# A change to a kernel

A Trainium2 kernel in raw Bass. Each change is traced through the code before it is run; then its result is given, and at the end why.

## The inputs

From the reference program:

~~~python
kernel_name = 'mk_decoder_postln_d1_seqx_r4_0fdf3f'
~~~

The reference program's inputs, by name, type and shape:

~~~text
x: float32 [8, 512, 256]
ctx_512: float32 [8, 1024, 128]
L0_attn_W_qkv: float32 [256, 3072]
L0_attn_RF: float32 [16, 64, 64]
L0_attn_W_out: float32 [1024, 256]
L0_attn_b_out: float32 [256]
L0_xattn_Wk: float32 [256, 256]
L0_xattn_bk: float32 [256]
L0_xattn_Wq: float32 [256, 256]
L0_xattn_bq: float32 [256]
L0_xattn_Wv: float32 [256, 256]
L0_xattn_bv: float32 [256]
L0_xattn_Wck: float32 [128, 256]
L0_xattn_bck: float32 [256]
L0_xattn_Wcq: float32 [256, 256]
L0_xattn_bcq: float32 [256]
L0_xattn_Wcv: float32 [128, 256]
L0_xattn_bcv: float32 [256]
L0_xattn_Wp: float32 [256, 256]
L0_xattn_bp: float32 [256]
L0_ffn_gate_w: float32 [8, 256]
L0_ffn_gate_b: float32 [8]
L0_ffn_w1: float32 [8, 1024, 256]
L0_ffn_b1: float32 [8, 1024]
L0_ffn_w2: float32 [8, 256, 1024]
L0_ffn_b2: float32 [8, 256]
~~~

## The kernel

This version passes the check below. Parts that the changes do not touch are left out, as marked.

~~~python
import numpy as np
import concourse.bass as bass
from concourse import mybir
from contextlib import ExitStack
F32 = mybir.dt.float32
F32R = mybir.dt.float32r
BF16 = mybir.dt.bfloat16
I32 = mybir.dt.int32
U32 = mybir.dt.uint32
ALU = mybir.AluOpType
ACT = mybir.ActivationFunctionType
AX = mybir.AxisListType
P = 128
B, T, C = 8, 512, 256
NT = T // P
KC = C // P
LH, LD = 16, 64
LR = LH * LD
NPAIR = LH // 2
QUAD = 32
NQ = P // QUAD
XH, XD = 16, 16
TC_, CC = 1024, 128
NTC = TC_ // P
E, HID = 8, 1024
NHC = HID // P
LN_EPS = 1e-5
STAB = 1e-6
SCALE = float(1.0 / np.sqrt(XD))
NEG = -1e30
LOWEST = -3.0e38
ROWS = 2 * XD
MAXROW = 1
MCOLS = 2 * 2 * NT
ZW = 32
HG = 2
HP = P // HG
VW = XD + 1
RW = XD + 1
JOBS = [
    ("g0", "A", 0, ("rank",)), ("ksum", "D", 1, ("kf2",)), ("norm", "D", 2, ("gate",)), ("g1", "A", 3, ("kf3",)),
    ("bc0", "D", 0, ("g0",)), ("bc1", "D", 1, ("ksum",)), ("kc0", "A", 2, ("norm",)), ("kv", "A", 3, ("g1",)),
    ("bc2", "D", 0, ("bc0",)), ("bc3", "D", 1, ("bc1",)), ("m0", "A", 2, ("kc0",)), ("m1", "A", 3, ("kv",)),
    ("attn0", "D", 0, ("bc2",)), ("attn1", "D", 1, ("bc3",)), ("vc0", "A", 2, ("m0",)), ("vc1", "A", 3, ("m1",)),
    ("kc1", "A", 0, ("attn0",)), ("x1a", "A", 1, ("attn1",)), ("x1b", "D", 1, ("attn1",)), ("qc0", "D", 2, ("vc0",)), ("q0", "A", 3, ("vc1",)),
    ("k0", "D", 0, ("kc1",)), ("v", "A", 2, ("qc0",)), ("qc1", "A", 3, ("q0",)), ("q1", "A", 3, ("q0",)),
    ("k1", "A", 2, ("v",)), ("qf0", "A", 3, ("qc1", "q1")), ("qf1", "A", 2, ("k1",)),
    ("qf2", "A", 2, ()), ("yT", "A", 3, ()), ("proj0", "D", 0, ()), ("proj1", "D", 0, ()), ("qf3", "A", 1, ()),
    ("kf0", "A", 2, ("qf2",)), ("kf1", "A", 3, ("yT",)), ("x2T", "A", 0, ("proj0", "proj1")), ("gate", "D", 2, ("kf0",)),
    ("kf2", "A", 1, ("qf3",)), ("rank", "D", 0, ("x2T",)), ("kf3", "A", 3, ("kf1",))]
NQF = 4
NJ = len(JOBS)
JN = {name: n for n, (name, _, _, _) in enumerate(JOBS)}
WHO = {name: who for name, who, _, _ in JOBS}
SLOT = {name: slot for name, _, slot, _ in JOBS}
FORMER = {name: former for name, _, _, former in JOBS}
HALF = {"x1a": 0, "x1b": 1, "qc1": 0, "q1": 1, "proj0": 0, "proj1": 1}
ACT_AT = {name: sum(who == "A" for _, who, _, _ in JOBS[:n + 1]) for name, n in JN.items()}
DVE_AT = {name: sum(who == "D" for _, who, _, _ in JOBS[:n + 1]) for name, n in JN.items()}
N_ACT, N_DVE = ACT_AT["kf3"], DVE_AT["kf3"]
STAGED = ("kc0", "kc1", "qc0", "q0", "k0", "qc1", "q1", "k1")
HB = 2
PAIRS = XH // HB
SLOTS = 4
LEAD = SLOTS - 1
BANK = 512
LOAD = 2 * 16
LANDED = {p: 2 * LOAD * (p // SLOTS + 1) for p in range(PAIRS)}
EACH = 2 * LOAD * (PAIRS // SLOTS)
MAX_SELF = [[(3, 0)], [(2, 0), (0, 384)], [(1, 0)]]
EXP_SELF = [[(0, 0)], [(1, 0), (3, 384)], [(2, 0)]]
NSELF = len(EXP_SELF)
NU = NSELF + NTC
E_COLS = [512, 512, 256] + [BANK] * NTC
NMU = 2 * NT + len(MAX_SELF)
MBANKS = 3
MAXES = NMU * HB
ERING = 4
AHEAD = 10
ROW_AFTER = 4
FIRST_ROW = 2
BEHIND = 3
LATER = 2
SWAP = (0, 1)
def head_half(j, a):
    half = a ^ SWAP[j % 4 // 2]
    return slice(half * LD, (half + 1) * LD)
FIRST_PARTS = [("v", 1, 3), ("qc1", 0, 3), ("q1", 0, 3), ("k1", 0, 3),
               ("qf0", 0, 4), ("qf0", 1, 4), ("qf1", 0, 4), ("qf1", 1, 3)]
PARTS = {"v": 2, "qf0": 2, "qf1": 2, "qf2": 2, "qf3": 2, "kf2": 2}
def heads_order():
    maxima = []
    for p in range(PAIRS):
        maxima += [("max", p, m) for m in range(MAXES)]
    for p in range(PAIRS):
        at = maxima.index(("max", p, MAXES - 1)) + 1 + (FIRST_ROW if p == 0 else ROW_AFTER if p + 1 < PAIRS else 0)
        maxima.insert(at, ("row", p, 0))
    def take(count):
        taken = []
        while maxima and (count or maxima[0][0] == "row"):
            count -= maxima[0][0] == "max"
            taken.append(maxima.pop(0))
        return taken
    order = []
    for name, part, count in FIRST_PARTS:
        order += take(count)
        order.append(("part", name, part))
    order += take(MAXES + AHEAD - sum(count for _, _, count in FIRST_PARTS))
    turns, held = [], []
    steps = PAIRS * NU
    for k in range(steps + BEHIND):
        if k < steps:
            order.append(("exp", *divmod(k, NU)))
        order += take(HB)
        kept = order[-1][0] == "keep" or order[-1 - HB][0] == "keep" or order[-1 - HB - 1][0] == "keep"
        if k >= BEHIND:
            held.append(k - BEHIND)
        if held and held[0] % NU == 0 and held[0] and kept and k + 1 < steps + BEHIND:
            continue
        for m in held:
            order.append(("weigh", *divmod(m, NU)))
            if m % NU == 0 and turns:
                order.append(turns.pop())
            if m % NU == NU - 1:
                order.append(("keep", m // NU, 0))
                turns.append(("turn", m // NU, 0))
        held = []
    assert not maxima
    return order + [("part", "qf2", 0)] + turns + [("part", "qf2", 1)]
ORDER = heads_order()
def reciprocals_later():
    order = [e for e in ORDER if e[0] in ("max", "turn")]
    for p in range(PAIRS - 1):
        at = order.index(("turn", p, 0))
        order.insert(min(at + 1 + LATER, order.index(("turn", p + 1, 0))), order[at])
        del order[at]
    return order
DVE_ORDER = reciprocals_later()
RING = [e for e in ORDER if e[0] in ("max", "row", "turn")]
RING_AT = {e: n for n, e in enumerate(RING)}
NRING, NRED = len(RING), sum(e[0] == "max" for e in RING) + 1
LAST_TURN = ("turn", PAIRS - 1, 0)
RED_AT = {e: sum(f[0] == "max" or f == LAST_TURN for f in RING[:n + 1]) for n, e in enumerate(RING)}
NEXP = PAIRS * NU
TILE = 128
TH = TILE // P
NTILE = (B * T + E * (TILE - 1)) // TILE
assert NTILE % 2 == 1
MORE = T // TILE
CR = C + 1
E_STEPS = 30
NOBODY = float(1 << 20)
BLANKS = 3
GROUP = 512 // TILE
assert NTILE * TILE >= B * T + E * (TILE - 1) - (TILE - 1)
def decoder(nc, x, xT, ctxT, wqkT, wv_l, rf, w_out, b_out, wk, bk, wq, bq, wv, bv, wck, bck, wcq, bcq,
            wcv, bcv, wp, bp, gate_wT, gate_b, w1T, b1p, w2T, b2, ident_d, mask_qk, mask_kq, sel_d, fold_d,
            tri_d, iota_d, number_d, out, nb=B):
    xs = nc.dram_tensor("xs", [NTILE, TILE, CR], F32, kind="Internal").ap()
    ctx = ExitStack()
    with ctx:
        ident = ctx.enter_context(nc.sbuf_tensor("ident", [P, P], F32))
        eid = ctx.enter_context(nc.sbuf_tensor("eid", [P, NTILE], I32))
        s_moved = ctx.enter_context(nc.semaphore("s_moved"))
        s_w2 = ctx.enter_context(nc.semaphore("s_w2"))
        s_w = [ctx.enter_context(nc.semaphore(f"s_w{i}")) for i in range(2)]
        b1s = [ctx.enter_context(nc.sbuf_tensor(f"b1s{i}", [P, NHC], F32)) for i in range(2)]
        with nc.sbuf_tensor("w2s", [P, E * NHC * C], F32) as w2s, \
                nc.sbuf_tensor("w1s0", [P, KC, HID], F32) as w1s0, nc.sbuf_tensor("w1s1", [P, KC, HID], F32) as w1s1:
            pass
        w1s = [w1s0, w1s1]
        attentions(nc, x, xT, ctxT, wqkT, wv_l, rf, w_out, b_out, wk, bk, wq, bq, wv, bv, wck, bck,
                   wcq, bcq, wcv, bcv, wp, bp, gate_wT, gate_b, w2T, ident_d, mask_qk, mask_kq, sel_d, fold_d,
                   tri_d, iota_d, number_d, ident, eid, w2s, w1s, b1s, w1T, b1p, s_moved, s_w2, s_w, xs, nb)
        experts(nc, ident, eid, w2s, w1s, b1s, s_moved, s_w2, s_w, xs, w1T, b1p, b2, out)
def attentions(nc, x, xT, ctxT, wqkT, wv_l, rf, w_out, b_out, wk, bk, wq, bq, wv, bv, wck, bck,
               wcq, bcq, wcv, bcv, wp, bp, gate_wT, gate_b, w2T, ident_d, mask_qk, mask_kq, sel_d, fold_d,
               tri_d, iota_d, number_d, ident, eid, w2s, w1s, b1s, w1T, b1p, s_moved, s_w2, s_w, xs, nb):
    ctx = ExitStack()
    with ctx:
        def sb(name, shape, dt=F32):
            return ctx.enter_context(nc.sbuf_tensor(name, shape, dt))
        def sem(name):
            return ctx.enter_context(nc.semaphore(name))
        hk = [sb(f"hk{i}", [P, T + TC_]) for i in range(SLOTS)]
        hq = [sb(f"hq{i}", [P, 2 * T]) for i in range(SLOTS)]
        va = sb("va", [P, NT, XH, VW])
        mrow = [sb(f"mrow{i}", [MCOLS, P]) for i in range(2)]
        mpad = [sb(f"mpad{i}", [P, MCOLS]) for i in range(2)]
        zt = sb("zt", [P, 2 * NT * HB, VW])
        wq_s = sb("wq_s", [P, KC, C])
        wk_s = sb("wk_s", [P, KC, C])
        wcq_s = sb("wcq_s", [P, KC, C])
        wv_s = sb("wv_s", [P, KC, C])
        with nc.sbuf_tensor("den", [P, T], F32) as den, nc.sbuf_tensor("rhi", [P, T], F32R) as rhi, \
                nc.sbuf_tensor("rT", [P, T], F32R) as rT, nc.sbuf_tensor("ahead_c", [P, 912], F32), \
                nc.sbuf_tensor("big_c", [P, 4 * LR], F32) as big_c:
            pass
        es = sb("es", [P, ERING, HB * BANK])
        vca = sb("vca", [P, NTC, XH, VW])
        sb("behind_c", [P, 272])
        big_a = sb("big_a", [P, NPAIR * T])
        with nc.sbuf_tensor("big_b", [P, NT * LR], F32) as big_b:
            pass
        stage = {"kc": sb("stage_kc", [P, KC, TC_]), "qc": sb("stage_qc", [P, KC, T]),
                 "q": sb("stage_q", [P, KC, T]), "k": sb("stage_k", [P, KC, T])}
        causal = sb("causal", [P, NT * P], BF16)
        sel = sb("sel", [P, NPAIR, P], F32R)
        lowrow = sb("lowrow", [P, 1])
        rowno = sb("rowno", [P, 1], I32)
        rowin = sb("rowin", [P, 1], I32)
        onescol = sb("onescol", [P, 1])
        wqf = sb("wqf", [P, KC, LR])
        wkf = sb("wkf", [P, KC, LR])
        wvl = sb("wvl", [P, KC, LR])
        wo = sb("wo", [P, NPAIR, C])
        wp_s = sb("wp_s", [P, KC, C])
        wck_s = sb("wck_s", [P, C])
        wcv_s = sb("wcv_s", [P, C])
        gw_s = sb("gw_s", [P, KC, E])
        bias_c = sb("bias_c", [P, 4, KC])
        bo_bc = sb("bo_bc", [P, C])
        bp_bc = sb("bp_bc", [P, C])
        bv_c = sb("bv_c", [P, 2, KC])
        gb_bc = sb("gb_bc", [P, E])
        rank8 = sb("rank8", [P, E])
        x_s = sb("x_s", [P, NT, C])
        xT_s = sb("xT_s", [P, KC, T])
        ctxT_s = sb("ctxT_s", [P, TC_])
        phiq = big_a[:].rearrange("p (j t) -> p j t", j=NPAIR)
        phik = big_b[:].rearrange("p (i r) -> p i r", i=NT)
        rfbd = big_a[:, 0:NPAIR * P].rearrange("p (j r) -> p j r", j=NPAIR)
        wqkT_s = big_b[:].rearrange("p (j c) -> p j c", j=2 * NPAIR)
        g_s = big_c[:, 0:KC * LR].rearrange("p (k r) -> p k r", k=KC)
        m_s = big_c[:, KC * LR:KC * LR + NPAIR * C].rearrange("p (j c) -> p j c", j=NPAIR)
        sel_f = big_c[:, 0:NPAIR * P].rearrange("p (j r) -> p j r", j=NPAIR)
        kvh = sb("kvh", [P, NPAIR, LD])
        ksbd = sb("ksbd", [P, NPAIR * QUAD + 4])
        xb = sb("xb", [P, NT, C])
        r_s = sb("r_s", [P, NT, C])
        stats = sb("stats", [P, NT, 6])
        mv = sb("mv", [P, 4, NT])
        nwt = sb("nwt", [P, 5, NT])
        nwi = sb("nwi", [P, 2, NT], I32)
        x1 = sb("x1", [P, NT, CR])
        x1T = sb("x1T", [P, KC, T])
        craw = [sb(f"craw{i}", [P, NT, HB, 2]) for i in range(2)]
        zk = sb("zk", [P, 2, T // 2])
        rec = sb("rec", [P, 2 * NT * HB])
        yn = sb("yn", [P, 2 * NT * HB, XD])
        y_s = sb("y_s", [P, NT, C])
        psum01 = y_s[:].rearrange("p i c -> p (i c)")
        psum23 = r_s[:].rearrange("p i c -> p (i c)")
        yT_s = g_s[:, :, 0:T]
        lg = sb("lg", [P, NT, E])
        lmax = sb("lmax", [P, NT])
        lw = sb("lw", [P, NT, E])
        tri = sb("tri", [P, P], BF16)
        ones = sb("ones", [P, P], BF16)
        onehot = sb("onehot", [P, NT, E], BF16)
        iota = sb("iota", [P, B * NT])
        number = sb("number", [P, B * NT])
        upto = sb("upto", [P, NTILE])
        full_at = sb("full_at", [P, MORE])
        below = sb("below", [P, E + 1, E])
        ranked = sb("ranked", [P, (NT + 1) * E])
        place = sb("place", [P, E])
        room = sb("room", [P, E])
        over = sb("over", [P, E])
        more = sb("more", [P, E, MORE])
        fresh = sb("fresh", [P, E])
        prior = sb("prior", [P, E + 1, E])
        first = sb("first", [P, E + 1])
        used = sb("used", [P, 1])
        anew = sb("anew", [P, E])
        apart = sb("apart", [P, E])
        where = sb("where", [P, NT, E])
        slotf = sb("slotf", [P, NT])
        slot = sb("slot", [P, NT], U32)
        begun = kvh[:].rearrange("p j r -> p (j r)")[:, 0:NTILE * E].rearrange("p (t e) -> p t e", e=E)
        owner = sb("owner", [P, NTILE])
        newer = sb("newer", [P, NTILE])
        known = sb("known", [P, NTILE])
        ps = [ctx.enter_context(nc.psum_tensor(f"ps{i}", [P, 2 * BANK], F32)) for i in range(4)]
        eslot = [ps[2], ps[3]]
        mbank = [ps[0][:, 0:BANK], ps[0][:, BANK:2 * BANK], ps[1][:, 0:BANK]]
        zbank = ps[1][:, BANK:2 * BANK]
        s_const = sem("s_const")
        s_wqk = [sem(f"s_wqk{n}") for n in range(4)]
        s_zrf = sem("s_zrf")
        s_rf = sem("s_rf")
        s_sel = sem("s_sel")
        s_zsel = sem("s_zsel")
        s_rows = sem("s_rows")
        s_setup = sem("s_setup")
        s_wprod = sem("s_wprod")
        s_x = sem("s_x")
        s_ctx = sem("s_ctx")
        s_early = sem("s_early")
        s_minus = sem("s_minus")
        s_relu = sem("s_relu")
        s_fold = sem("s_fold")
        s_tile = sem("s_tile")
        s_act = sem("s_act")
        s_dve = sem("s_dve")
        s_dstep = sem("s_dstep")
        s_xb = sem("s_xb")
        s_ln = sem("s_ln")
        s_cross = [sem(f"s_cross{i}") for i in range(SLOTS)]
        s_self = [sem(f"s_self{i}") for i in range(SLOTS)]
        s_ring = sem("s_ring")
        s_red = sem("s_red")
        s_max = sem("s_max")
        s_turned = sem("s_turned")
        s_mrow = sem("s_mrow")
        s_sc = sem("s_sc")
        s_exp = sem("s_exp")
        s_av = sem("s_av")
        s_cut = sem("s_cut")
        s_vone = sem("s_vone")
        s_past = sem("s_past")
        s_psum = sem("s_psum")
        s_keep = sem("s_keep")
        s_zt = sem("s_zt")
        s_rec = sem("s_rec")
        s_yn = sem("s_yn")
        s_ys = sem("s_ys")
# ... lines 328 to 333 left out
        def sums_of():
            return yn[:].rearrange("p (w t a) d -> p w t (a d)", w=2, t=NT)
        def cur(b, per, k):
            return b * per + (per + k)
        block = ctx.enter_context(nc.Block())
        WJ = NPAIR // 2
        LOADS = 31
        SEL_DMA = 4 * NQ
        xs_flat = xs.rearrange("t r c -> (t r c)").rearrange("(p n) -> p n", p=P)
        blank = x1[:].rearrange("p i c -> p (i c)")[:, 0:BLANKS * CR]
        NZ = NTILE * TILE // (P * BLANKS)
        assert NZ * P * BLANKS == NTILE * TILE
        @block.sync
        def _(sp):
            def const(dst, src):
                sp.dma_start(dst, src).then_inc(s_const, 16)
# ... lines 350 to 358 left out
            def load_x(b):
                sp.dma_start(x_s[:], x[b].rearrange("(i p) c -> p i c", p=P)).then_inc(s_x, 16)
                sp.dma_start(xT_s[:], xT[b].rearrange("(k p) t -> p k t", p=P)).then_inc(s_x, 16)
            def load_context(b):
                sp.dma_start(ctxT_s[:], ctxT[b]).then_inc(s_ctx, 16)
# ... lines 364 to 382 left out
            for n, src in enumerate((bk, bck, bq, bcq)):
                sp.dma_start(bias_c[:, n, :], src.rearrange("(k p) -> p k", p=P),
                             allow_slow_non_contiguous=True).then_inc(s_const, 16)
            for n, src in enumerate((bv, bcv)):
                sp.dma_start(bv_c[:, n, :], src.rearrange("(k p) -> p k", p=P),
                             allow_slow_non_contiguous=True).then_inc(s_const, 16)
            for dst, src in ((bo_bc, b_out), (bp_bc, bp), (gb_bc, gate_b)):
                const(dst[:], src.rearrange("(a c) -> a c", a=1).broadcast_to([P, dst.shape[1]]))
# ... lines 391 to 399 left out
            def staged(b, *names):
                for name in names:
                    if WHO[name] == "A":
                        sp.wait_ge(s_act, cur(b, N_ACT, ACT_AT[name]))
                    else:
                        sp.wait_ge(s_dve, cur(b, N_DVE, DVE_AT[name]))
                    sp.sem_inc(s_pace, 1)
            def load(name, p, to, col, done):
                of, first = stage[name], p % (PAIRS // 2) * HB * XD
                w = of.shape[-1]
                for u in range(2):
                    sp.dma_start(to[p % SLOTS][u * HB * ROWS:(u + 1) * HB * ROWS:2, col:col + w],
                                 of[first:first + HB * XD, p // (PAIRS // 2), :]).then_inc(done[p % SLOTS], 16)
            def load_cross_keys(p):
                load("kc", p, hk, T, s_cross)
            def load_cross_queries(p):
                load("qc", p, hq, T, s_cross)
            def load_own_queries(p):
                load("q", p, hq, 0, s_self)
            def load_own_keys(p):
                load("k", p, hk, 0, s_self)
            def place_maxima(b, p):
                sp.wait_ge(s_turned, cur(b, PAIRS, p + 1))
                sp.sem_inc(s_pace, 1)
                for a in range(HB):
                    at = a * ROWS + MAXROW
                    sp.dma_start(hq[p % SLOTS][at:at + 1, :].rearrange("p (n c) -> p n c", c=P),
                                 mrow[p % 2][a * 2 * NT:(a + 1) * 2 * NT, :]).then_inc(s_mrow, 16)
            sp.wait_ge(s_minus, SLOTS)
            with sp.Fori(0, nb) as b:
# ... lines 430 to 449 left out
                for p in range(PAIRS):
                    place_maxima(b, p)
                    if 1 <= p < PAIRS - LEAD:
                        if p == 1:
                            staged(b, "kc1", "qc1", "q1", "k1")
                        sp.wait_ge(s_sc, cur(b, NEXP, p * NU))
                        sp.sem_inc(s_pace, 1)
                        load_cross_keys(p + LEAD)
# ... lines 458 to 472 left out
        def _(pool):
# ... lines 474 to 483 left out
            def first_sum():
                nc.gpsimd.tensor_tensor(psum01, phik[:, 0, :], phik[:, 1, :], ALU.add).then_inc(s_psum, 1)
# ... lines 486 to 488 left out
            with pool.Fori(0, nb) as b:
# ... lines 490 to 501 left out
                def cut(p, n):
                    k = p * NU + n
                    pool.wait_ge(s_exp, cur(b, NEXP, k + 1))
                    pool.sem_inc(s_past, 1)
                    for j, col in EXP_SELF[n]:
                        block = es[:, k % ERING, :].rearrange("p (a c) -> p a c", a=HB)[:, :, col:col + P]
                        last = nc.gpsimd.affine_select(block, block, [[0, HB], [1, P]], ALU.is_ge, 0.0, base=0,
                                                       channel_multiplier=-1)
                    last.then_inc(s_cut, 1)
                def results(p):
                    pool.wait_ge(s_rec, b * (PAIRS - 1) + (p + 1))
                    pool.sem_inc(s_past, 1)
                    nc.gpsimd.tensor_tensor(yn[:], zt[:, :, 0:XD], rec[:].unsqueeze(2).broadcast_to([P, 2 * NT * HB, XD]),
                                            ALU.mult).then_inc(s_yn, 1)
                    pool.wait_ge(s_yn, b * (PAIRS - 1) + (p + 1))
                    pool.sem_inc(s_past, 1)
                    rows = sums_of()
                    nc.gpsimd.tensor_tensor(y_s[:, :, p * HB * XD:(p + 1) * HB * XD], rows[:, 0], rows[:, 1],
                                            ALU.add).then_inc(s_ys, 1)
                for kind, p, n in ORDER:
                    if kind == "exp" and n < NSELF:
                        cut(p, n)
                    elif kind == "turn" and p < PAIRS - 1:
                        results(p)
                pool.wait_ge(s_act, cur(b, N_ACT, ACT_AT["kf1"]))
# ... lines 527 to 536 left out
        def _(pe):
# ... lines 538 to 542 left out
            for q in range(2):
                for n in range(2):
                    pe.wait_ge(s_wqk[2 * q + n], 16)
                    for c in range(2):
                        for j in range(n * WJ, (n + 1) * WJ):
                            last = mm(ps[2 * q + c][:, j * P:(j + 1) * P], wqkT_s[:, q * NPAIR + j, c * P:(c + 1) * P],
                                      rfbd[:, j, :], start=True, stop=True)
                        if n == 1:
                            last.then_inc(s_wprod, 1)
            def ready(b, name, act=None, dve=None, hold=False):
                n = JN[name]
                a = [ACT_AT[f] - (JN[f] > n) * N_ACT for f in FORMER[name] if WHO[f] == "A"]
# ... lines 555 to 565 left out
                return ps[SLOT[name]]
            def job(b, name, fill, act=None, dve=None, hold=False):
                fill(ready(b, name, act, dve, hold)).then_inc(s_tile, 1)
            def part(b, name, n, fill):
                last = fill(ready(b, name) if n == 0 else ps[SLOT[name]], (n,))
                if n == PARTS[name] - 1:
                    last.then_inc(s_tile, 1)
            def ring_slot(b, entry):
                n = RING_AT[entry]
                if n >= MBANKS:
                    kind, p, _ = former = RING[n - MBANKS]
                    if kind == "row":
                        pe.wait_ge(s_turned, cur(b, PAIRS, p + 1))
                    elif kind == "turn" and former != LAST_TURN:
                        pe.wait_ge(s_zt, cur(b, PAIRS - 1, p + 1))
                    else:
                        pe.wait_ge(s_red, cur(b, NRED, RED_AT[former]))
                return mbank[n % MBANKS]
            def max_unit(b, p, m):
# ... lines 585 to 592 left out
                if n >= 2 * NT:
                    for t, col in MAX_SELF[n - 2 * NT]:
                        w = (t + 1) * P
                        last = mm(pb[:, col:col + w], hq[i][at, t * P:(t + 1) * P], hk[i][at, 0:w], start=True, stop=True)
                else:
                    t, half = divmod(n, 2)
                    last = mm(pb, hq[i][at, T + t * P:T + (t + 1) * P],
                              hk[i][at, T + half * BANK:T + (half + 1) * BANK], start=True, stop=True)
                last.then_inc(s_ring, 1)
            def maxima_rows(b, p):
                pb = ring_slot(b, ("row", p, 0))
                pe.wait_ge(s_max, cur(b, PAIRS, p + 1))
                tr(pb[0:MCOLS, 0:P], mpad[p % 2][:], ident[:]).then_inc(s_ring, 1)
            def exp_scores(b, p, n):
                i, k = p % SLOTS, p * NU + n
                if n == 0:
                    pe.wait_ge(s_mrow, (b * PAIRS + p + 1) * HB * 16)
# ... lines 610 to 614 left out
                for j, col in (EXP_SELF[n] if n < NSELF else [(n - NSELF, 0)]):
                    key, query, w = (j * P, j * P, T - j * P) if n < NSELF else (T + j * P, T, T)
                    for a in range(HB):
                        last = mm(pb[a][:, col:col + w], hk[i][rows[a], key:key + P], hq[i][rows[a], query:query + w],
                                  start=True, stop=True)
                last.then_inc(s_sc, 1)
            def weigh(b, p, n):
                if p == 0 and n == 0:
                    pe.wait_ge(s_vone, b + 1)
                if n == 0:
                    pe.wait_ge(s_keep, cur(b, PAIRS, p))
                e, own = es[:, (p * NU + n) % ERING], n < NSELF
                if own:
                    pe.wait_ge(s_cut, cur(b, PAIRS * NSELF, p * NSELF + n + 1))
                else:
                    pe.wait_ge(s_exp, cur(b, NEXP, p * NU + n + 1))
                z = zbank[:, 0:T // 2] if own else zbank[:, T // 2:T]
                for j, col in (EXP_SELF[n] if own else [(n - NSELF, 0)]):
                    first = j if own else 0
                    for f in range(2):
# ... lines 635 to 637 left out
                        for a in range(HB):
# ... lines 639 to 643 left out
                            last = mm(z[row:row + VW, (2 - len(tiles)) * P:2 * P], (va if own else vca)[:, j, p * HB + a, :], weights,
                                      start=n in (0, NSELF), stop=n in (NSELF - 1, NU - 1))
                last.then_inc(s_av, 1)
            def turn_results(b, p):
                pb = ring_slot(b, ("turn", p, 0))
                pe.wait_ge(s_keep, cur(b, PAIRS, p + 1))
                for w in range(2):
                    for c in range(2):
                        col = (w * 2 + c) * P
                        last = tr(pb[:, col:col + P], zk[:, w, c * P:(c + 1) * P], ident[:])
                last.then_inc(s_ring, 1)
            def qfeat(i):
                def fill(t, halves=(0, 1)):
                    for a in halves:
                        j = 2 * i + a
                        for c in range(KC):
                            last = mm(t[:, a * T:(a + 1) * T], wqf[:, c, j * P:(j + 1) * P],
                                      xT_s[:, c, :], start=c == 0, stop=c == KC - 1)
                    return last
                return fill
            def kfeat(i):
                def fill(t, halves=(0, 1)):
                    for half in halves:
                        for c in range(KC):
                            last = mm(t[:, half * 512:(half + 1) * 512], xT_s[:, c, i * P:(i + 1) * P],
                                      wkf[:, c, half * 512:(half + 1) * 512], start=c == 0, stop=c == KC - 1)
                    return last
                return fill
# ... lines 672 to 686 left out
            with pe.Fori(0, nb) as b:
                def gstep(t, m, i, half):
                    return mm(t[:, half * 512:(half + 1) * 512], x_s[:, i, m * P:(m + 1) * P],
                              phik[:, i, half * 512:(half + 1) * 512], start=i == 0, stop=i == NT - 1)
                def fsum(t, columns):
                    for j in columns:
                        last = mm(t[:, j:j + 1], psum01[:, j * P:(j + 1) * P], onescol[:], start=True, stop=True)
                    return last
                def normprod(t):
                    for j in range(NPAIR):
                        q = j % NQ * QUAD
                        last = mm(t[q:q + QUAD, 0:T], ksbd[:, j * QUAD:(j + 1) * QUAD], phiq[:, j, :],
                                  start=j < NQ, stop=j >= NPAIR - NQ)
                    return last
# ... lines 701 to 721 left out
                def kvprod(t):
                    for j in range(NPAIR):
                        for c in range(KC):
                            for a in range(2):
                                at, own = head_half(j, a), slice(j * P + a * LD, j * P + (a + 1) * LD)
                                last = mm(t[at, j * LD:(j + 1) * LD], wvl[:, c, own], g_s[:, c, own],
                                          start=c == 0, stop=c == KC - 1)
                    return last
                def kcprod(m):
                    def fill(t):
                        for half in range(2):
                            last = mm(t[:, half * 512:(half + 1) * 512], wck_s[:, m * P:(m + 1) * P],
                                      ctxT_s[:, half * 512:(half + 1) * 512], start=True, stop=True)
                        return last
                    return fill
                def mprod(k):
                    def fill(t):
                        for first in range(2):
                            for s in range(2):
                                n = 2 * s + first
                                for a in range(2):
                                    at, j = head_half(4 * k + n, a), 4 * k + n
                                    last = mm(t[a * LD:(a + 1) * LD, n * C:(n + 1) * C], kvh[at, j, :], wo[at, j, :],
                                              start=True, stop=True)
                        return last
                    return fill
                def spread(k):
                    def fill(t):
                        for a in range(2):
                            last = mm(t[:, a * T:(a + 1) * T], sel[:, 2 * k + a, :], rT[:], start=True, stop=True)
                        return last
                    return fill
# ... lines 754 to 759 left out
                job(b, "bc3", spread(3))
                job(b, "m0", mprod(0), act="kv", hold=True)
                job(b, "m1", mprod(1), hold=True)
                def attn(half):
                    def fill(t):
                        for k in range(2):
                            if half == 0 and k == 1:
                                pe.wait_ge(s_act, cur(b, N_ACT, ACT_AT["m1"]))
                                pe.wait_ge(s_dve, cur(b, N_DVE, DVE_AT["bc3"]))
                            for a in range(2):
                                i = 2 * half + a
                                for j in range(4 * k, 4 * k + 4):
                                    last = mm(t[:, a * BANK:a * BANK + C], phiq[:, j, i * P:(i + 1) * P], m_s[:, j, :],
                                              start=j == 0, stop=j == NPAIR - 1)
                        return last
# ... lines 775 to 777 left out
                def vcprod(k):
                    def fill(t):
                        for a in range(4):
                            last = mm(t[:, a * C:(a + 1) * C], ctxT_s[:, (4 * k + a) * P:(4 * k + a + 1) * P],
                                      wcv_s[:], start=True, stop=True)
                        return last
                    return fill
# ... lines 785 to 787 left out
                def turn(src):
                    def fill(t):
                        for c in range(KC):
                            for i in range(NT):
                                last = tr(t[:, c * T + i * P:c * T + (i + 1) * P], src[:, i, c * P:(c + 1) * P], ident[:])
                        return last
                    return fill
                def turn_half(src, c):
                    def fill(t):
                        for i in range(NT):
                            last = tr(t[:, i * P:(i + 1) * P], src[:, i, c * P:(c + 1) * P], ident[:])
                        return last
                    return fill
                pe.wait_ge(s_ln, cur(b, 2, 1))
                job(b, "x1a", turn_half(x1, 0))
                job(b, "x1b", turn_half(x1, 1))
                def proj(w, m, leads=False):
                    def fill(t):
                        for c in range(KC):
                            if leads and c == 1:
                                pe.wait_ge(s_dve, cur(b, N_DVE, DVE_AT["x1b"]))
                            last = mm(t[:, 0:T], w[:, c, m * P:(m + 1) * P], x1T[:, c, :],
                                      start=c == 0, stop=c == KC - 1)
                        return last
                    return fill
                def rows(src, w, tiles=range(NT)):
                    def fill(t):
                        for n, i in enumerate(tiles):
                            for c in range(KC):
                                last = mm(t[:, n * C:(n + 1) * C], src[:, c, i * P:(i + 1) * P], w[:, c, :],
                                          start=c == 0, stop=c == KC - 1)
                        return last
                    return fill
                job(b, "qc0", proj(wcq_s, 0, True), act="x1a")
                job(b, "q0", proj(wq_s, 0))
                job(b, "k0", proj(wk_s, 0))
                def values(t, halves):
                    for i in range(2 * halves[0], 2 * halves[0] + 2):
                        for c in range(KC):
                            last = mm(t[:, i * C:(i + 1) * C], x1T[:, c, i * P:(i + 1) * P], wv_s[:, c, :],
                                      start=c == 0, stop=c == KC - 1)
                    return last
                part(b, "v", 0, values)
                pe.wait_ge(s_dve, cur(b, N_DVE, DVE_AT["k0"]))
                for kind, p, n in ORDER:
# ... lines 833 to 844 left out
                    elif p in ("qc1", "q1", "k1"):
                        job(b, p, proj({"qc1": wcq_s, "q1": wq_s, "k1": wk_s}[p], 1))
                    elif p == "qf0" and n == 0:
                        pe.wait_ge(s_x, (b + 2) * 32)
                        part(b, p, n, qfeat(0))
# ... lines 850 to 862 left out
                def gate(t):
                    for i in range(NT):
                        for c in range(KC):
                            last = mm(t[:, i * E:(i + 1) * E], x1T[:, c, i * P:(i + 1) * P], gw_s[:, c, :],
                                      start=c == 0, stop=c == KC - 1)
                    return last
                job(b, "gate", gate, act="x2T")
                part(b, "kf2", 1, kfeat(2))
                def rank(t):
                    mm(t[:, 0:NT * E], tri[:], onehot[:].rearrange("p i e -> p (i e)"), start=True, stop=False)
                    for i in range(NT - 1):
                        mm(t[:, (i + 1) * E:NT * E], ones[:], onehot[:, i].unsqueeze(1).broadcast_to([P, NT - 1 - i, E]),
                           start=False, stop=i == NT - 2)
                    for i in range(NT):
                        last = mm(t[:, NT * E:(NT + 1) * E], ones[:], onehot[:, i], start=i == 0, stop=i == NT - 1)
                    return last
# ... lines 879 to 881 left out
        def _(act):
# ... lines 883 to 886 left out
            def relu_q(i, t):
                return nc.scalar.activation(phiq[:, 2 * i:2 * i + 2, :], t[:].rearrange("p (a t) -> p a t", a=2), ACT.Relu)
            def relu_k(i, t):
                return nc.scalar.activation(phik[:, i, :], t[:], ACT.Relu)
# ... lines 891 to 895 left out
            with act.Fori(0, nb) as b:
                def full(name):
                    act.wait_ge(s_tile, cur(b, NJ, JN[name] + 1))
                    if name in HALF:
                        return ps[SLOT[name]][:, HALF[name] * BANK:(HALF[name] + 1) * BANK]
                    return ps[SLOT[name]]
                t = full("g0")
                nc.scalar.activation(g_s[:, 0, :], t[:], ACT.Copy).then_inc(s_act, 1)
                def stage_part(name, bias_n):
                    m = int(name[-1])
                    of = stage[name[:-1]]
                    nc.scalar.activation(of[:, m, :], full(name)[:, 0:of.shape[-1]], ACT.Identity,
                                         bias=bias_c[:, bias_n, m:m + 1]).then_inc(s_act, 1)
# ... lines 909 to 926 left out
                def values():
                    nc.scalar.activation(va[:, :, :, 0:XD], full("v")[:].rearrange("p (i h d) -> p i h d", i=NT, h=XH),
                                         ACT.Copy).then_inc(s_act, 1)
                def maxima_rows(p):
                    n = RING_AT["row", p, 0]
                    act.wait_ge(s_ring, cur(b, NRING, n + 1))
                    nc.scalar.activation(mrow[p % 2][:], mbank[n % MBANKS][0:MCOLS, 0:P], ACT.Copy).then_inc(s_turned, 1)
                def exp_unit(p, n):
                    w, k = E_COLS[n], p * NU + n
                    act.wait_ge(s_sc, cur(b, NEXP, k + 1))
                    act.wait_ge(s_av, cur(b, NEXP, k + 1 - ERING))
                    nc.scalar.activation(es[:, k % ERING, :].rearrange("p (a c) -> p a c", a=HB)[:, :, 0:w],
                                         eslot[k % 2][:].rearrange("p (a c) -> p a c", a=HB)[:, :, 0:w],
                                         ACT.Exp, scale=SCALE).then_inc(s_exp, 1)
                def keep(p):
                    act.wait_ge(s_av, cur(b, NEXP, (p + 1) * NU))
                    if p:
                        act.wait_ge(s_ring, cur(b, NRING, RING_AT["turn", p - 1, 0] + 1))
                    nc.scalar.activation(zk[:].rearrange("p w t -> p (w t)"), zbank, ACT.Copy).then_inc(s_keep, 1)
                def turned(p):
                    s = RING_AT["turn", p, 0]
                    act.wait_ge(s_ring, cur(b, NRING, s + 1))
                    act.wait_ge(s_ys, cur(b, PAIRS, p))
                    tv = mbank[s % MBANKS].rearrange("p (n d) -> p n d", d=ZW)
                    nc.scalar.activation(zt[:], tv[:, :, 0:VW], ACT.Copy).then_inc(s_zt, 1)
                for kind, p, n in ORDER:
                    if kind == "row":
                        maxima_rows(p)
                    elif kind == "turn" and p < PAIRS - 1:
                        turned(p)
                    elif kind == "exp":
                        exp_unit(p, n)
                    elif kind == "keep":
                        keep(p)
                    elif p == "v":
                        values()
                    elif p in ("qc1", "q1", "k1"):
                        stage_part(p, {"qc1": 3, "q1": 2, "k1": 0}[p])
                    elif kind == "part" and n == 1:
                        relu_q(int(p[-1]), full(p)).then_inc(s_act, 1)
                t = full("yT")
# ... lines 968 to 976 left out
        def _(dve):
            v = nc.vector
            steps = [0]
            NSTEP = 70 - (PAIRS - 1)
            dve.sem_inc(s_ln, 2)
# ... lines 982 to 1028 left out
            def other_sums(psums):
                v.tensor_tensor(psum23, phik[:, 2, :], phik[:, 3, :], ALU.add).then_inc(s_psum, 1)
                dve.wait_ge(s_psum, psums)
                v.tensor_tensor(psum01, psum01, psum23, ALU.add).then_inc(s_psum, 1)
            dve.wait_ge(s_relu, 2 * NQF)
            other_sums(2)
            with dve.Fori(0, nb) as b:
                def step(ins):
                    steps[0] += 1
                    ins.then_inc(s_dstep, 1)
                    dve.wait_ge(s_dstep, b * NSTEP + steps[0])
                def full(name):
                    dve.wait_ge(s_tile, cur(b, NJ, JN[name] + 1))
                    if name in HALF:
                        return ps[SLOT[name]][:, HALF[name] * BANK:(HALF[name] + 1) * BANK]
                    return ps[SLOT[name]]
# ... lines 1045 to 1057 left out
                def stage_part(name, bias_n):
                    m = int(name[-1])
                    v.tensor_scalar(stage[name[:-1]][:, m, :], full(name)[:, 0:T], bias_c[:, bias_n, m:m + 1], None,
                                    ALU.add).then_inc(s_dve, 1)
# ... lines 1062 to 1065 left out
                def residual(name, half, apart=C):
                    t = full(name)
                    i = slice(2 * half, 2 * half + 2)
                    v.tensor_tensor(r_s[:, i, :], t[:, 0:2 * apart].rearrange("p (i c) -> p i c", i=2)[:, :, 0:C], xb[:, i, :],
                                    ALU.add).then_inc(s_dve, 1)
                    dve.wait_ge(s_dve, cur(b, N_DVE, DVE_AT[name]))
                    for i in range(2 * half, 2 * half + 2):
                        last = v.bn_stats(stats[:, i, :], r_s[:, i, :])
                    step(last)
                def layer_norm():
                    layer_norm_steps(v, step, r_s, x1[:, :, 0:C], stats, mv, nwt, nwi, s_ln)
# ... lines 1077 to 1086 left out
                def columns(p):
                    return mpad[p % 2][:].rearrange("p (a w t) -> p a w t", a=HB, w=2)
                def own_col(p, a, t):
                    return columns(p)[:, a, 0, t:t + 1]
                def reduce(p, m):
                    s = RING_AT["max", p, m]
                    n, a = divmod(m, HB)
                    if (n, a) == (2 * NT, 0) and p >= 2:
                        dve.wait_ge(s_ring, cur(b, NRING, RING_AT["row", p - 2, 0] + 1))
                        dve.sem_inc(s_held, 1)
# ... lines 1097 to 1112 left out
                def reciprocals(p):
                    dve.wait_ge(s_zt, cur(b, PAIRS - 1, p + 1))
                    v.reciprocal(rec[:], zt[:, :, XD]).then_inc(s_rec, 1)
# ... lines 1116 to 1128 left out
                for kind, p, n in DVE_ORDER:
                    if kind == "max":
                        reduce(p, n)
                    elif kind == "turn" and p == PAIRS - 1:
                        last_results()
                    elif kind == "turn":
# ... lines 1135 to 1152 left out
                def by_tile(of):
                    return of[:].unsqueeze(1).broadcast_to([P, NT, E])
# ... lines 1155 to 1184 left out
                other_sums(cur(b, 3, 2))
            assert steps[0] == NSTEP, steps[0]
def layer_norm_steps(v, step, src, dst, stats, mv, nwt, nwi, done, n=NT):
    even, odd = stats[:, :, 1:3], stats[:, :, 4:6]
# ... lines 1189 to 1208 left out
W_DMA = 2 * 16
def load_weights(sp, eid, w1s, b1s, w1T, b1p, done, t, i):
    e = sp.value_load(eid[0:1, bass.ds(t, 1)], min_val=0, max_val=E - 1)
    sp.dma_start(w1s[i][:], w1T[bass.ds(e, 1)].rearrange("a (k p) h -> p (a k) h", p=P)).then_inc(done[i], 16)
    sp.dma_start(b1s[i][:], b1p[bass.ds(e, 1)].rearrange("a p k -> (a p) k")).then_inc(done[i], 16)
def experts(nc, ident, eid, w2s, w1s, b1s, s_moved, s_w2, s_w, xs, w1T, b1p, b2, out):
    ctx = ExitStack()
    with ctx:
        def sb(name, shape, dt=F32):
            return ctx.enter_context(nc.sbuf_tensor(name, shape, dt))
        def sem(name):
            return ctx.enter_context(nc.semaphore(name))
# ... lines 1221 to 1234 left out
        px = ctx.enter_context(nc.psum_tensor("px", [P, 512], F32))
        ph = [ctx.enter_context(nc.psum_tensor(f"ph{i}", [P, 512], F32)) for i in range(2)]
        py = [ctx.enter_context(nc.psum_tensor(f"py{i}", [P, TH, 512], F32)) for i in range(2)]
# ... lines 1238 to 1257 left out
            def load_rows(t, i):
                sp.dma_start(xin[i][:], xs[bass.ds(t, 1)].rearrange("a (n p) c -> p (a n) c", p=P)).then_inc(s_in[i], 16)
# ... lines 1260 to 1277 left out
        def _(pool):
# ... lines 1279 to 1282 left out
            def begin(t, i, landed, former=None):
                pool.wait_ge(s_in[i], landed)
                e = pool.value_load(eid[0:1, bass.ds(t, 1)], min_val=0, max_val=E - 1)
                pool.wait_ge(s_yr, t + 1)
                nc.gpsimd.tensor_tensor(base[i][:], xin[i][:, :, 0:C],
                                        b2s[:, bass.ds(e * C, C)].unsqueeze(1).broadcast_to([P, TH, C]), ALU.add)
                if former is not None:
                    pool.wait_ge(s_out[i], former)
                    pool.sem_inc(s_sent, 1)
                nc.gpsimd.tensor_copy(home[i][:], xin[i][:, :, C]).then_inc(s_base, 1)
            def send(t, i):
                pool.wait_ge(s_base, t + 2)
                pool.sem_inc(s_past, 1)
                pool.wait_ge(s_ln, t + 1)
                pool.sem_inc(s_past, 1)
                for n in range(TH):
                    nc.gpsimd.indirect_dma_start(
                        out_rows, bass.IndirectOffsetOnAxis(home[i][:, n:n + 1], 0), yo[i][:, n, :], None,
                        bounds_check=B * T - 1, oob_is_err=False).then_inc(s_out[i], 16)
            ROWS = TH * 16
            begin(0, 0, IN_DMA)
# ... lines 1304 to 1316 left out
        def _(pe):
# ... lines 1318 to 1320 left out
            def turn(i):
                for k in range(KC):
                    for n in range(TH):
                        last = tr(px[:, k * TILE + n * P:k * TILE + (n + 1) * P], xin[i][:, n, k * P:(k + 1) * P], ident[:])
                last.then_inc(s_xt, 1)
            pe.wait_ge(s_in[0], IN_DMA)
            turn(0)
            pe.wait_ge(s_w2, W2_DMA)
            def tile(tt, i, more=True):
                e = pe.value_load(eid[0:1, bass.ds(tt * 2 + i, 1)], min_val=0, max_val=E - 1)
                pe.wait_ge(s_w[i], (tt + 1) * W_DMA)
# ... lines 1332 to 1352 left out
            with pe.Fori(0, NTILE // 2) as tt:
                for i in range(2):
                    tile(tt, i)
            tile(NTILE // 2, 0, False)
        @block.scalar
        def _(act):
            act.sem_inc(s_ha, 2 * NH2)
            def copy_turned(i):
                nc.scalar.activation(xinT[i][:], px[:, 0:KC * TILE].rearrange("p (k t) -> p k t", k=KC), ACT.Copy).then_inc(s_xc, 1)
            act.wait_ge(s_xt, 1)
            copy_turned(0)
            def tile(tt, i, more=True):
                for c in range(NH2):
                    g = i * NH2 + c
                    act.wait_ge(s_h, tt * (2 * NH2) + (2 * NH2 + g + 1))
                    for a in range(GROUP):
                        last = nc.scalar.activation(hT[i][:, GROUP * c + a, :], ph[g % 2][:, a * TILE:(a + 1) * TILE],
                                                    ACT.Relu, bias=b1s[i][:, GROUP * c + a:GROUP * c + a + 1])
                    last.then_inc(s_ha, 1)
                if more:
                    act.wait_ge(s_xt, tt * 2 + (i + 2))
                    copy_turned(1 - i)
            with act.Fori(0, NTILE // 2) as tt:
                for i in range(2):
                    tile(tt, i)
            tile(NTILE // 2, 0, False)
        @block.vector
        def _(dve):
            v = nc.vector
            steps = [0]
            dve.sem_inc(s_yr, 2)
            def tile(tt, i):
                def tile_step(ins):
                    steps[0] += 1
                    ins.then_inc(s_step, 1)
                    dve.wait_ge(s_step, tt * E_STEPS + steps[0])
                dve.wait_ge(s_y, tt * 2 + (i + 2))
                dve.wait_ge(s_base, tt * 2 + (i + 2))
# ... lines 1391 to 1398 left out
            with dve.Fori(0, NTILE // 2) as tt:
                for i in range(2):
                    tile(tt, i)
            assert steps[0] == E_STEPS, steps[0]
            steps[0] = 0
            tile(NTILE // 2, 0)
_ORDER = ("x xT ctxT wqkT wv_l rf w_out b_out wk bk wq bq wv bv wck bck wcq bcq wcv bcv wp bp "
          "gate_wT gate_b w1T b1p w2T b2 ident mask_qk mask_kq sel fold tri iota number").split()
def kernel(**inputs):
# ... lines 1408 to 1436 left out
    a["number"] = a["iota"] * P + at[:, None].astype(np.float32)
    nc = _bacc.Bacc("TRN2", target_bir_lowering=False, num_devices=1)
    arrays, args = {}, []
    for name in _ORDER:
        arrays[f"in_{name}"] = c(a[name])
        args.append(nc.dram_tensor(f"in_{name}", a[name].shape, mybir.dt.from_np(a[name].dtype), kind="ExternalInput").ap())
    args.append(nc.dram_tensor("out_0", (B, T, C), F32, kind="ExternalOutput").ap())
# ... lines 1444 to 1447 left out
~~~

## The check

Each version is built for the chip and then run in the instruction-level simulator with its race detector on. The run must end, and the outputs must be finite and agree with the reference within bounds. A version can fail by a data race, a semaphore race, a deadlock, NaN or inf, wrong values, a read of memory that it has not written, or a refusal by the build. The simulator fills memory that was never written with NaN and refuses most reads of bytes that still belong to an earlier tile. The race detector takes semaphore waits and drains, with what follows from them, as order. Queue order serves between TensorE's matmuls and transposes, except in the row-tile case below; on another engine it does not order a compute instruction's write after an earlier compute instruction's read, whatever the distance. It also counts as data races, when nothing orders them, two engines on one PSUM bank and 32-partition quadrant, reads included; two matmuls from different row tiles of one tiling mode into one bank and quadrant; and two Pool instructions in which different Q7 cores both read or both write the same 16 partitions, the cores being counted from each operand's start partition. A wait on an engine's compute instruction covers its earlier compute instructions. Most reads of SBUF or PSUM bytes last written under another tensor's name are refused, padding included.

## Change 1, to the kernel above

~~~diff
--- before.py
+++ after.py
@@ -76,7 +76,8 @@
 MBANKS = 3
 MAXES = NMU * HB
 ERING = 4
-AHEAD = 10
+AHEAD = 8
+MORE_FIRST = 4
 ROW_AFTER = 4
 FIRST_ROW = 2
 BEHIND = 3
@@ -111,19 +112,19 @@
     for k in range(steps + BEHIND):
         if k < steps:
             order.append(("exp", *divmod(k, NU)))
-        order += take(HB)
-        kept = order[-1][0] == "keep" or order[-1 - HB][0] == "keep" or order[-1 - HB - 1][0] == "keep"
+        order += take(HB + (k < MORE_FIRST))
+        kept = any(e[0] == "keep" for e in order[-2 - HB:])
         if k >= BEHIND:
             held.append(k - BEHIND)
         if held and held[0] % NU == 0 and held[0] and kept and k + 1 < steps + BEHIND:
             continue
         for m in held:
             order.append(("weigh", *divmod(m, NU)))
-            if m % NU == 0 and turns:
-                order.append(turns.pop())
             if m % NU == NU - 1:
                 order.append(("keep", m // NU, 0))
                 turns.append(("turn", m // NU, 0))
+        if held and held[0] % NU == 0 and turns:
+            order.append(turns.pop())
         held = []
     assert not maxima
     return order + [("part", "qf2", 0)] + turns + [("part", "qf2", 1)]
~~~

### Trace

1. Hunks in order.
 - `AHEAD` 10 to 8 and `MORE_FIRST = 4`: the prefix of `ORDER` and the first four steps hold other numbers of "max" entries. These use `mbank`, `s_ring` and `s_red`.
 - `take(HB + (k < MORE_FIRST))`: three maxima in steps 0 to 3, two afterwards.
 - `kept`: was positions -1, -3 and -4 of `order`; is now all of `order[-4:]`, since HB = 2.
 - The "turn" moves from directly after the first weigh to after all held weighs. It uses `mbank`, `zk`, `s_keep` and `s_zt`.

2. Counts. NMU = 2*4 + 3 = 11, MAXES = 22, PAIRS = 8, so there are 176 maxima. NU = 3 + 8 = 11 and steps = 88. `FIRST_PARTS` sums to 27, so the prefix takes 22 + 8 - 27 = 3 more, giving 30 (32 before). Steps 0 to 3 take 12, reaching 42. The remaining 134 go two per step over 67 steps, k = 4 to 70. Does `assert not maxima` hold? The last row is inserted with offset 0 directly after the last max, and `take` carries rows along, so the list is empty after k = 70. The assertion holds.

3. Does the prefix starve pair 0? Pair 0's 22 maxima lie within the first 24, and its row, with `FIRST_ROW = 2`, comes after 24 maxima. The prefix covers 30, so ("row", 0, 0) precedes ("exp", 0, 0). `pe.wait_ge(s_mrow, (b * PAIRS + p + 1) * HB * 16)` for p = 0 therefore has its producer earlier in the order.

4. First pair boundary. At k = 13, weigh 10 and then ("keep", 0, 0) are appended. At k = 14 the tail is keep, exp 14, max, max (if no row falls in that step). Keep stands at -4, so `kept` is true and `held` = [11] is carried. At k = 15 three more entries push keep to -7, so weighs 11 and 12 follow, then the turn. Does the ring survive one carry? exp 15 uses slot 15 % 4 = 3, as does unit 11. ACT waits `s_av` for unit 11, while PE has issued scores 15 and then goes on to weigh 11. PE need not issue scores 16 first. The order itself permits this. Whether a max in between blocks depends partly on `reduce`, which is partly left out.

5. Moved turn: can `zk` be overwritten before it is read? Turn p still follows keep p, and keep p+1 carries `act.wait_ge(s_ring, cur(b, NRING, RING_AT["turn", p - 1, 0] + 1))`, with its own p one higher. That wait orders the overwrite.

6. Late boundary, after the maxima end. Unit 77 starts pair 7 and is due at k = 80; the list has been empty since k = 70. At k = 79, `held` = [76], 76 % 11 = 10, so weigh 76 and ("keep", 6, 0) are appended. No turn follows, as 76 % 11 is not 0.
 - k = 80: exp 80 is appended, no maxima. Keep is at -2. The old expression skipped -2; the new one sees it. `held` = [77], 77 % 11 = 0, 81 < 91: `continue`.
 - k = 81: exp 81; keep at -3, `kept` true; `held` = [77, 78], `continue`.
 - k = 82: exp 82; keep at -4, `kept` true; `held` = [77, 78, 79], `continue`.
 - k = 83: exp 83; keep at -5, false. Weighs 77, 78, 79, 80 follow, then turn 6.

7. Can four exponentials precede weigh 77? ACT runs `act.wait_ge(s_av, cur(b, NEXP, k + 1 - ERING))`. For k = 81 this asks for 78 weighs, that is weigh 77 finished. exp 80 asks for 77 weighs, which weigh 76 supplies. So ACT stops at exp 81 until PE reaches weigh 77.
 On PE the order is scores 80, 81, 82, 83, weigh 77. `eslot[k % 2]` has two slots: scores 82 replaces unit 80's scores, and scores 83 replaces unit 81's in `ps[3]`. The wait of `exp_scores` for the freed slot is in lines left out. No printed wait orders that PE write after the ACT read, and the passing order (scores k issued after only weigh k - 4 or earlier) cannot supply it by itself; a wait for exp k - 2 must therefore be there. For k = 83 it is exp 81.

8. The cycle: PE at scores 83 waits for ACT's exp 81; exp 81 waits for `s_av` from weigh 77; weigh 77 stands behind scores 83 in PE's queue. MATMULs start in program order by the Trainium skill's TensorE page, so weigh 77 cannot pass. Pool and DVE cannot add to `s_av`; only `last.then_inc(s_av, 1)` in `weigh` does. This occurs in the first batch, at pair 7.

9. Weighing: building the lists raises nothing, and the earlier boundaries show one carry only. The triple carry at k = 80 to 82 is fixed by Python and met on every schedule. The forecast is a hang between PE and ACT; were the hidden slot wait absent, it would be a race on `ps[3]` instead, which is less likely.

Verdict before the run: it deadlocks (chance of passing: 4 in 100).

### Result

The version deadlocked.

~~~text
DeadlockException: Deadlock detected!
simulate(): machine quiescent with 15 timeline(s) still parked — deadlock:
  Core 0: PE waits for ACT, ACT waits for PE.
  The program has branches, so an instruction said to be still to come may never run.
  Core 0: PE is stuck at I-2776 (Matmult, kernel.py:619): s_exp (Sem142) is 169 and must be >= 170. ACT I-3087 (Activation, kernel.py:939) adds 1 on each pass of its loop, and ACT is stuck in that loop at I-3590; 87 more instructions would add to it.
  Core 0: ACT is stuck at I-3590 (Activation, kernel.py:939): s_av (Sem143) is 165 and must be >= 166. PE I-1227 (Matmult, kernel.py:645) adds 1 on each pass of its loop, and PE is stuck in that loop at I-2776; 87 more instructions would add to it.
  Core 0: PL is stuck at I-595 (EventSemaphore, just before kernel.py:515): s_rec (Sem150) is 6 and must be >= 7. DVE I-4213 (Reciprocal, kernel.py:1116) adds 1 on each pass of its loop, and DVE is stuck in that loop at I-4749; 6 more instructions would add to it.
  Core 0: DVE is stuck at I-4749 (Reciprocal, kernel.py:1116): s_zt (Sem149) is 13 and must be >= 14. ACT I-3183 (Activation, kernel.py:952) adds 1 on 
~~~

## Trying a fix

Steps 6 to 8 hold. PE at `s_exp` 169 of 170 is scores 83 awaiting exp 81; ACT at `s_av` 165 of 166 is exp 81 awaiting weigh 77, both offset by NEXP = 88. The widened `kept` repeats the carry, so the repair must limit it to one step.

~~~diff
--- before.py
+++ after.py
@@ -117,5 +117,5 @@
         if k >= BEHIND:
             held.append(k - BEHIND)
-        if held and held[0] % NU == 0 and held[0] and kept and k + 1 < steps + BEHIND:
+        if len(held) == 1 and held[0] % NU == 0 and held[0] and kept and k + 1 < steps + BEHIND:
             continue
         for m in held:
~~~

At k = 81 `held` is [77, 78], so weighs 77 and 78 and turn 6 follow exp 81. Scores 81 needs at most exp 79, and exp 81 then gets weigh 77. Earlier boundaries already carry only once, so their order stays. The late single carry is new against the passing order, and the deadlock may have hidden a fault in the tail or the next batch; no printed wait suggests one. Chance of passing: 88 in 100.

The patched version passed the check.

The run confirms that stopping at one carry ends the deadlock; the patched version was not run on a chip. The patch cures the fault and gives up only the carries at k = 81 and 82. "so the repair must limit it to one step" is too strict: two carried steps would still put weigh 77 ahead of scores 83. By the same count, restoring the old positions in `kept` would also remove this cycle, at the price of the widened test. Neither of these two alternatives was run.

## Why change 1 failed

The rule comes from code and message: with two `eslot` slots and four `es` slots, scores k must stand after weigh k - 6 in PE's order. Two carried steps keep to that, and the third, at k = 82, does not. Before the change, the skipped position -2 prevented any carry at k = 80. A chip would hang too (not run): the Trainium skill's page on hangs lists unsatisfiable semaphore waits as a cause.

The trace in hindsight. The forecast was right, by the true cause. Steps 6 to 8 decided it. The message's 170 and 166, less 88, are counts of 82 and 78; counted from zero, the missing ones are exp 81 and weigh 77.

Step 8 overstates one point: "only `last.then_inc(s_av, 1)` in `weigh` does". The value 165 is 77 weighs plus 88, so left-out code supplied 88 before the loop. The cycle is unaffected.

Step 7 inferred a wait in the left-out part of `exp_scores`; the message confirms it. That also settles the conditional race on `ps[3]` in step 9: it was not the failure here. The patched version passed with the moved turn and the new maxima counts still in place, so neither of them needed undoing.

To carry over. When a schedule generator decides to defer work by looking back a fixed number of list entries, run it where other entries have run out, and compare the deferred count with what the waits on all the rings between producer and consumer allow.
